# A change to a kernel

A Trainium2 kernel in raw Bass. Each change is traced through the code before it is run; then its result is given, and at the end why.

## The inputs

The reference program's inputs, by name, type and shape:

~~~text
x: float32 [8, 112, 256]
ctx_1024: float32 [8, 375, 256]
mask_Bx1xSxS2_ik1: int32 [8, 1, 112, 375]
L0_attn_Wa_w: float32 [256, 256]
L0_attn_Wa_b: float32 [256]
L0_attn_Wb_w: float32 [256, 256]
L0_attn_Wb_b: float32 [256]
L0_attn_Wo_w: float32 [256, 256]
L0_attn_Wo_b: float32 [256]
L0_attn_C_w: float32 [256, 256]
L0_attn_C_b: float32 [256]
L0_attn_ln_g: float32 [256]
L0_attn_ln_b: float32 [256]
L0_attn_f1_w: float32 [1024, 256]
L0_attn_f1_b: float32 [1024]
L0_attn_f2_w: float32 [256, 1024]
L0_attn_f2_b: float32 [256]
L0_attn_p_w: float32 [256, 256]
L0_attn_p_b: float32 [256]
L0_attn_head_weights: float32 [16]
L0_xattn_Wq: float32 [256, 256]
L0_xattn_bq: float32 [256]
L0_xattn_Wk: float32 [256, 256]
L0_xattn_bk: float32 [256]
L0_xattn_Wv: float32 [256, 256]
L0_xattn_bv: float32 [256]
L0_ffn_w_router: float32 [256, 8]
L0_ffn_w_gating: float32 [256, 8]
L0_ffn_w_gate: float32 [8, 256, 1024]
L0_ffn_w_up: float32 [8, 256, 1024]
L0_ffn_w_down: float32 [8, 1024, 256]
~~~

## The kernel

This version passes the check below. Parts that the changes do not touch are left out, as marked.

~~~python
import concourse.bass as bass
from concourse import mybir
from contextlib import ExitStack
F32 = mybir.dt.float32
F32R = mybir.dt.float32r
I32 = mybir.dt.int32
ALU = mybir.AluOpType
ACT = mybir.ActivationFunctionType
AX = mybir.AxisListType
B, S, D = 8, 112, 256
SK = 375
H, DH = 16, 16
P = 128
KB = D // P
T = B * S
HALF = T // 2
BH = B // 2
FF = 1024
NF = FF // P
E = 8
KT, NK = 125, 3
HH = H // KB
# ... lines 23 to 25 left out
MR = S + HH
VW = DH + 1
RING = 4
LEAD = RING - 1
LN_EPS = 1e-5
MASKED = -1e30
W_A, W_B, W_O, W_C, W_P, W_Q, W_K, W_V = range(8)
# ... lines 33 to 40 stand in the diff
UNDER_X3 = (2 * B * D + 4 * KB * T + BH * D + D + 6 * HALF + NF * D - BESIDE
            - (E * T + 5 * T + B * 2 * E + 4 * B + B * E + B + T))
LN3_PARTS = (slice(0, BH), slice(BH, B - 1), slice(B - 1, B))
LAG = 2
def decoder_layer(nc, x, context, mask, square, ff1, ff2, columns, rows, router, gate, up, down, constants, out):
    ctx = ExitStack()
    with ctx:
        def sb(name, shape, dt=F32, to=ctx):
            return to.enter_context(nc.sbuf_tensor(name, shape, dt))
        def sem(name):
            return ctx.enter_context(nc.semaphore(name))
        xs = sb("xs", [S, B, D])
        consts = sb("consts", [P, P + HG + HH])
        cols = sb("cols", [P, 18])
        rowv = sb("rowv", [KT, 7, D])
        wsq = sb("wsq", [P, 8, KB, D])
        wrt = sb("wrt", [P, KB, 2 * E])
# ... lines 58 to 66 left out
        w2hi = sb("w2hi", [P, 2, NF // 2 * D], F32R, to=ffw)
# ... lines 68 to 71 left out
        qhi, qlo = qhl[:, 0, :, :], qhl[:, 1, :, :]
        ident = consts[:, 0:P]
        headmask = consts[:, P:P + HG]
        rowmask = consts[:, P + HG:P + HG + HH]
        cw_dram = nc.dram_tensor("cw_dram", (E, T), F32, kind="Internal").ap()
        bank = ctx.enter_context(nc.psum_tensor("bank", [P, 8, 512], F32))
        one = ctx.enter_context(ExitStack())
        zt = sb("zt", [S, B, D], to=one)
        xn = sb("xn", [S, B, D], to=one)
        nT = sb("nT", [P, KB, T], to=one)
# ... lines 82 to 88 stand in the diff
        fT = sb("fT", [P, 2, HALF], to=one)
        fhi = sb("fhi", [P, 2, HALF], F32R, to=one)
        flo = sb("flo", [P, 2, HALF], F32R, to=one)
        w2lo = sb("w2lo", [P, 2, NF // 2 * D], F32R, to=one)
        one.close()
        two = ctx.enter_context(ExitStack())
        weighed = sb("weighed", [MR, KB, HH, S], F32R, to=two)
        prob = sb("prob", [KT, KB, NK, HH * S], to=two)
        qb = [[], []]
        for part in ("high", "low"):
            qb[1].append(sb(f"qb1_{part}", [P, NG, HG, S], F32R, to=two))
        osum = sb("osum", [S, H], to=two)
        orec = sb("orec", [S, H], to=two)
        att = sb("att", [S, H, DH], to=two)
        smaxT = sb("smaxT", [MR, KB, S], to=two)
        mbias = sb("mbias", [MR, 2, SK + 1], F32R, to=two)
        smax = sb("smax", [S, KB, MR], to=two)
# ... lines 106 to 111 stand in the diff
        cxt = sb("cxt", [P, 2, KB, SK], to=two)
        keys = sb("keys", [P, 2, NG, SK + 1], F32R, to=two)
        qboth = sb("qboth", [P, 2, NG, S], to=two)
        vs = sb("vs", [KT, 2, NK, H, VW], to=two)
        mask_in = sb("mask_in", [S, 2, SK], I32, to=two)
        some = sb("some", [S, 2, 1], to=two)
        two.close()
        three = ctx.enter_context(ExitStack())
        x3hi, x3lo = qhi, qlo
        cwb = sb("cwb", [P, E, T], to=three)
# ... lines 122 to 124 left out
        lg = sb("lg", [S, B, 2, E], to=three)
        lmax = sb("lmax", [S, B, 2], to=three)
        lsum = sb("lsum", [S, B, 2], to=three)
        cw = sb("cw", [S, B, E], to=three)
        cws = sb("cws", [S, B], to=three)
        cwT = sb("cwT", [E, T], to=three)
        sb("under_x3", [P, UNDER_X3], to=three)
        hlo = sb("hlo", [P, 2, T], F32R, to=three)
        yw = sb("yw", [P, KB, T], to=three)
        acc = sb("acc", [P, KB, T], to=three)
        three.close()
        in_x = [sem(f"in_x{n}") for n in range(2)]
        in_consts, in_rows, in_ab, in_oc, in_pq, in_kv, in_router = map(
            sem, ("in_consts", "in_rows", "in_ab", "in_oc", "in_pq", "in_kv", "in_router"))
        in_ff = [sem(f"in_ff{n}") for n in range(2)]
        in_ctx = [sem(f"in_ctx{n}") for n in range(2)]
        in_mask = [sem(f"in_mask{n}") for n in range(2)]
        in_w = [sem(f"in_w{n}") for n in range(2)]
        out_cw, in_cw, out_done = sem("out_cw"), sem("in_cw"), sem("out_done")
        var_ready, rstd_ready, norm_ready = sem("var_ready"), sem("rstd_ready"), sem("norm_ready")
        dve_step = sem("dve_step")
        pool_step = sem("pool_step")
        turned, turned_out = sem("turned"), sem("turned_out")
        ab_done, a_ready, b_ready, h_ready = sem("ab_done"), sem("a_ready"), sem("b_ready"), sem("h_ready")
        z_done, z_ready, zb_ready, u_ready = sem("z_done"), sem("z_ready"), sem("zb_ready"), sem("u_ready")
        ffw_hi, ffw_lo, u_split = sem("ffw_hi"), sem("ffw_lo"), sem("u_split")
        fhi_ready = sem("fhi_ready")
        f1_done, gelu_ready, f_split, f2_done, v_ready = (
            sem("f1_done"), sem("gelu_ready"), sem("f_split"), sem("f2_done"), sem("v_ready"))
        p_done, x1_ready, q_done, q_float, q_ready = (
            sem("p_done"), sem("x1_ready"), sem("q_done"), sem("q_float"), sem("q_ready"))
        kv_done, khi_ready, kv_out, mb_ready, mb_some = (
            sem("kv_done"), sem("khi_ready"), sem("kv_out"), sem("mb_ready"), sem("mb_some"))
        qboth_ready, qb_ready, s_done, max_ready = (
            sem("qboth_ready"), sem("qb_ready"), sem("s_done"), sem("max_ready"))
        maxT_done, maxT_out, weighed_ready = sem("maxT_done"), sem("maxT_out"), sem("weighed_ready")
        st_done, exp_done, pv_done, o_out, o_step = (
            sem("st_done"), sem("exp_done"), sem("pv_done"), sem("o_out"), sem("o_step"))
        att_consts = sem("att_consts")
        passed = sem("passed")
        x3_float, x3_split, lg_done, soft_exp, lg_ready, cw_ready, cwT_done, cwT_ready = map(
# ... lines 166 to 176 stand in the diff
            eng.wait_ge(s, count + started(s))
        def at_all(eng, *counts):
            for s, n in counts:
                at(eng, s, n)
                eng.sem_inc(passed, 1)
        def begin(eng, *sems):
            for s in sems:
                eng.sem_inc(s, started(s))
        def half(b):
            return slice(b * HALF, (b + 1) * HALF)
        def seq(b):
            return slice(b * S, (b + 1) * S)
        def pair(n):
            return bank[:, n:n + 2, 0:HALF]
# ... lines 191 to 206 left out
        def _(sp):
# ... lines 208 to 210 left out
            sp.dma_start(cols[:, :], columns).then_inc(in_consts, 16)
# ... lines 212 to 217 left out
            sp.dma_start(raw[:, 1, 0:NF * D], ff2.rearrange("p n d -> p (n d)")).then_inc(in_ff[1], 16)
            sp.dma_start(wsq[:, W_K:W_V + 1, :, :], square[:, W_K:W_V + 1, :, :]).then_inc(in_kv, 16)
            def load_experts(e, s):
                f = slice(s * FF // 2, (s + 1) * FF // 2)
                n = slice(s * NF // 2, (s + 1) * NF // 2)
# ... lines 223 to 231 left out
            sp.dma_start(wrt[:, :, :], router).then_inc(in_router, 16)
# ... lines 233 to 245 left out
            with sp.Fori(1, E) as e:
# ... lines 247 to 250 left out
            for n in range(4):
                sp.wait_ge(fin_out, n + 1)
# ... lines 253 to 255 left out
        def _(pool):
# ... lines 257 to 261 left out
            begin(pool, weighed_ready, acc_done)
# ... lines 263 to 274 left out
            def add_ln_b(h):
# ... lines 276 to 278 left out
                pool.tensor_tensor(zb[:, :, :], zt[:, h * BH:(h + 1) * BH, :],
                                   rowv[0:S, R_B, :].unsqueeze(1).to_broadcast([S, BH, D]), ALU.add)\
# ... lines 281 to 293 left out
            for f in range(2 * NF):
                hidden_low(f)
                if f == NF + 4:
                    rsqrt(2, 0)
            def spread(b, s, k):
                pool.wait_ge(qboth_ready, b + 1)
                for part, dst in enumerate(qb[s]):
# ... lines 301 to 304 left out
            def weigh_rows(b, k, first=False):
                at(pool, maxT_out, 2 * b + k + 1)
                if not first:
# ... lines 308 to 324 left out
            def split_low(e, n):
                at(pool, w_hi, 8 * e + n + 1)
                for what in range(3):
                    ins = pool.tensor_tensor(chunk(wlo, n % RING, what), raw_chunk(n // 4, n % 4, what),
# ... lines 329 to 331 left out
                for s in range(2):
                    attend(2 * i + s, s)
            attend(6, 0)
            rsqrt(3, 0)
            weigh_rows(B - 1, 1)
            rsqrt(3, 1, LN3_PARTS[1])
# ... lines 338 to 345 stand in the diff
            at(pool, o_out, B)
            link(pool.memset(acc[:, :, :], 0.0))
            for n in range(LEAD, NF):
                split_low(0, n)
# ... lines 350 to 365 stand in the diff
            def turn_out(n, dst):
                act.wait_ge(turned, n + 1)
                if TB[n][1] == TB[n][0] + 1:
                    ins = act.activation(dst, pair(TB[n][0]), ACT.Copy)
                else:
                    for k in range(KB):
# ... lines 372 to 380 stand in the diff
                                   bias=cols[:, C_A + m:C_A + m + 1]).then_inc(a_ready, 1)
            for n, hi in enumerate((w1hi, w2hi)):
                act.wait_ge(in_ff[n], 16)
                for c in range(2):
                    act.activation(hi[:, c, :], raw[:, n, c * FF:(c + 1) * FF], ACT.Copy).then_inc(ffw_hi, 1)
            def key_high(b, s, k, kbank=7):
                act.wait_ge(kv_done, 5 * b + k + 1)
                for i in range(2):
                    own = slice(i * GP, (i + 1) * GP)
                    ins = act.activation(keys[own, s, 2 * k + i, 0:SK], bank[own, kbank, 0:SK], ACT.Identity,
                                         bias=cols[own, C_K + k:C_K + k + 1])
# ... lines 392 to 394 left out
            turn_out(2, uT[:, :, half(0)])
            key_high(0, 0, 1, 6)
            def hidden_high(f):
                n = f % NF
# ... lines 399 to 401 left out
                act.activation(fT[:, f % 2, :], bank[:, f % 2, 0:HALF], ACT.Gelu,
                               bias=cols[:, C_F1 + n:C_F1 + n + 1]).then_inc(gelu_ready, 1)
# ... lines 404 to 407 left out
            for f in range(2 * NF):
                hidden_high(f)
                if f == 5:
                    turn_out(3, uT[:, :, half(1)])
                if f == NF + 6:
                    turn_out(4, nT[:, :, half(0)])
# ... lines 414 to 423 left out
            def max_out(b, k):
                at(act, maxT_done, 2 * b + k + 1)
                at(act, weighed_ready, 2 * (2 * b + k) - 2)
                act.activation(smaxT[:, k, :], bank[0:MR, 7, 0:S], ACT.Copy)\
                   .then_inc(maxT_out, 1)
            def exps(b, u):
                k, t = u // NK, u % NK
                at(act, st_done, 6 * b + u + 1)
                at(act, pv_done, 2 * b + k - 1)
                act.activation(prob[:, k, t, :].rearrange("p (g t) -> p g t", g=2),
                               bank[0:KT, 2 + 2 * (u % 2):4 + 2 * (u % 2), 0:HG * S], ACT.Exp).then_inc(exp_done, 1)
            act.wait_ge(q_ready, 1)
# ... lines 436 to 442 stand in the diff
                    act.wait_ge(in_w[n // 4], 48 * (e + 1))
                at(act, chunk_used, c + 1 - RING)
                for what in range(3):
                    ins = act.activation(chunk(whi, n % RING, what), raw_chunk(n // 4, n % 4, what), ACT.Copy)
                ins.then_inc(w_hi, 1)
            def attend(b, s, more):
# ... lines 449 to 461 left out
                if not more:
                    split_high(0, 1)
                    turn_out(6, x3T[:, :, half(0)])
                exps(b, 4)
                if more:
                    max_out(b + 1, 0)
                else:
                    split_high(0, 2)
                exps(b, 5)
# ... lines 471 to 476 stand in the diff
            act.wait_ge(lg_ready, 1)
            for j, scale in enumerate((1.0, GATE_SCALE)):
                act.activation(lg[:, :, j, :], lg[:, :, j, :], ACT.Exp, scale=scale).then_inc(soft_exp, 1)
            def silu(e, n):
                f = 8 * e + n
                act.wait_ge(g_done, f + 1)
# ... lines 483 to 485 left out
            def weights_out():
                act.wait_ge(cwT_done, 1)
                act.activation(cwT[:, :].rearrange("e (h t) -> e h t", h=2), bank[0:E, 6:8, 0:HALF], ACT.Copy)\
               .then_inc(cwT_ready, 1)
            def expert(e, more, first=False):
                for n in range(NF):
                    silu(e, n)
                    if first and n == 1:
                        weights_out()
                    if n < NF - LEAD:
                        split_high(e, n + LEAD)
                    elif more:
                        split_high(e + 1, n + LEAD - NF)
            expert(0, True, True)
            with act.Fori(1, E - 1) as e:
                expert(e, True)
            expert(E - 1, False)
        @block.vector
        def _(dve):
            count = [0]
            def did(ins):
                count[0] += 1
                ins.then_inc(dve_step, 1)
            def sync():
                dve.wait_ge(dve_step, count[0])
            begin(dve, kv_out, max_ready, o_out, h_float, h_split, y_out)
            def sequences(h, bs):
                return range(bs.start, bs.stop) if bs else range(h * BH, (h + 1) * BH)
            def statistics(ln, h, src, bs=None):
                bs = sequences(h, bs)
                for b in bs:
                    did(dve.bn_stats(stats[:, ln, b, :], src[:, b, :]))
                sync()
                for b in bs:
                    did(dve.bn_aggr(mv[:, ln, b, :], stats[:, ln, b, :]))
                sync()
                dve.tensor_scalar(var[:, ln, bs.start:bs.stop], mv[:, ln, bs.start:bs.stop, 1], LN_EPS, None,
                                  ALU.add).then_inc(var_ready, 1)
            def normalize(ln, h, src, dst, bs=None):
                dve.wait_ge(rstd_ready, 2 * ln + h + 1)
                for b in sequences(h, bs):
                    did(dve.tensor_scalar(dst[:, b, :], src[:, b, :], mv[:, ln, b, 0:1], rstd[:, ln, b:b + 1],
                                          ALU.subtract, ALU.mult))
                sync()
            for h in range(2):
                dve.wait_ge(in_x[h], 16)
                statistics(0, h, xs)
                normalize(0, h, xs, xn)
                dve.sem_inc(norm_ready, 1)
            dve.wait_ge(in_rows, 16)
            did(dve.tensor_tensor(bsum[:, :], rowv[0:S, R_C, :], rowv[0:S, R_O, :], ALU.add))
            did(dve.tensor_tensor(xs[:, :, :], xs[:, :, :],
                                  rowv[0:S, R_P, :].unsqueeze(1).to_broadcast([S, B, D]), ALU.add))
# ... lines 539 to 541 left out
            for h in range(2):
                for m in range(KB):
                    dve.wait_ge(ab_done, 4 * h + 2 + m + 1)
                    dve.tensor_scalar(bT[:, m, half(h)], bank[:, 4 + m, 0:HALF], cols[:, C_B + m:C_B + m + 1], None,
                                      ALU.add).then_inc(b_ready, 1)
                for m in range(KB):
                    dve.wait_ge(a_ready, 2 * h + m + 1)
                    first = aT[:, m, half(h)].rearrange("p (b t) -> p b t", b=BH)[:, :, 0:1]
                    did(dve.memset(first, 0.0))
                    sync()
                    dve.wait_ge(b_ready, 2 * h + m + 1)
                    dve.tensor_tensor_scan(hT[:, m, half(h)], aT[:, m, half(h)], bT[:, m, half(h)], 0.0,
                                           ALU.mult, ALU.add).then_inc(h_ready, 1)
            def key_low(b, s, k, kbank=7):
                dve.wait_ge(khi_ready, KB * b + k + 1)
                for i in range(2):
                    own, other = slice(i * GP, (i + 1) * GP), slice((1 - i) * GP, (2 - i) * GP)
                    ins = dve.scalar_tensor_tensor(
                        keys[other, s, 2 * k + i, 0:SK], bank[own, kbank, 0:SK], cols[own, C_K + k:C_K + k + 1],
                        keys[own, s, 2 * k + i, 0:SK].bitcast(F32), ALU.add, ALU.subtract)
                ins.then_inc(kv_out, 1)
            def values(b, s, t):
                dve.wait_ge(kv_done, 5 * b + KB + t + 1)
                dve.tensor_tensor(vs[:, s, t, :, 0:DH], bank[0:KT, 7, 0:D].rearrange("t (h d) -> t h d", h=H),
                                  rowv[:, R_V, :].rearrange("t (h d) -> t h d", h=H), ALU.add).then_inc(kv_out, 1)
            def z_of(h):
                for n in range(2):
                    dve.wait_ge(z_done, 2 * h + n + 1)
                    zs = slice(h * BH + 2 * n, h * BH + 2 * n + 2)
                    did(dve.tensor_tensor(zt[:, zs, :], bank[0:S, ZB[h] + n, :].rearrange("s (b d) -> s b d", b=2),
                                          bsum[:, :].unsqueeze(1).to_broadcast([S, 2, D]), ALU.add))
                sync()
                bs = slice(h * BH, (h + 1) * BH)
                did(dve.tensor_tensor(zt[:, bs, :], zt[:, bs, :],
# ... lines 576 to 578 left out
            def u_of(h):
                statistics(1, h, zt)
                for b in range(h * BH, (h + 1) * BH):
                    did(dve.scalar_tensor_tensor(xn[:, b, :], zt[:, b, :], mv[:, 1, b, 0:1], rowv[0:S, R_G, :],
                                                 ALU.subtract, ALU.mult))
                sync()
                dve.wait_ge(rstd_ready, 2 + h + 1)
                dve.wait_ge(zb_ready, h + 1)
                for b in range(h * BH, (h + 1) * BH):
                    ins = dve.scalar_tensor_tensor(xn[:, b, :], xn[:, b, :], rstd[:, 1, b:b + 1],
                                                   zb[:, b - h * BH, :], ALU.mult, ALU.add)
                ins.then_inc(u_ready, 1)
            def split_u(h):
                dve.wait_ge(turned_out, 2 + h + 1)
                did(dve.tensor_copy(uhi[:, :, half(h)], uT[:, :, half(h)]))
                sync()
                dve.tensor_tensor(ulo[:, :, half(h)], uT[:, :, half(h)], uhi[:, :, half(h)].bitcast(F32),
                                  ALU.subtract).then_inc(u_split, 1)
            def v_of(h):
                dve.wait_ge(f2_done, NF * (h + 1))
                for m in range(KB):
# ... lines 600 to 606 stand in the diff
                    did(dve.tensor_tensor(xs[:, xb, :], bank[0:S, PB[h] + n, :].rearrange("s (b d) -> s b d", b=2),
# ... lines 608 to 632 stand in the diff
            v_of(0)
            x1_of(0)
            query(0, 0)
            query(0, 1)
            split_q(0)
            def mask_bias(b, s, loads, first=False):
                dve.wait_ge(in_mask[s], loads)
                if not first:
# ... lines 641 to 647 left out
            def row_max(b, s, h):
                at_all(dve, (s_done, H * b + h + 2), (max_ready, H * b + h),
                       *([(maxT_done, 2 * (b - 1) + h // HH + 1)] if h % HH == 0 else []))
                for i in range(2):
                    dve.tensor_tensor_reduce(out=scored[:, i, :], in0=bank[0:S, i, 0:SK],
                                             in1=mbias[0:S, s, 0:SK].bitcast(F32), scale=1.0, scalar=3 * MASKED,
                                             op0=ALU.add, op1=ALU.max,
                                             accum_out=smax[:, h // HH, S + h % HH + i:S + h % HH + i + 1])\
                       .then_inc(max_ready, 1)
            def output(b, s):
                at(dve, pv_done, 2 * b + 2)
                o = bank[0:S, 6, 0:H * VW].rearrange("s (h v) -> s h v", h=H)
# ... lines 660 to 664 left out
                                  ALU.mult).then_inc(o_step, 1)
                dve.wait_ge(o_step, 3 * b + 3)
                xb = xs[:, bass.ds(b, 1), :].rearrange("s o d -> s (o d)")
                dve.tensor_tensor(xb, xb, att[:, :, :].rearrange("s h d -> s (h d)"), ALU.add).then_inc(o_out, 1)
            v_of(1)
            dve.tensor_copy(smax[:, :, 0:S], ident[0:S, 0:S].unsqueeze(1).to_broadcast([S, KB, S]))\
               .then_inc(att_consts, 1)
# ... lines 672 to 683 stand in the diff
                    row_max(b, s, h)
                if before:
                    output(b - 1, 1 - s)
                mask_bias(b + 1, 1 - s, loads)
                key_low(b + 1, 1 - s, 1)
                row_max(b + 1, 1 - s, 0)
                values(b + 1, 1 - s, 0)
                row_max(b + 1, 1 - s, 2)
                row_max(b + 1, 1 - s, 4)
                values(b + 1, 1 - s, 1)
# ... lines 694 to 699 stand in the diff
                    attend(b, s, True, 16 * (i + 2))
            def ln3(part):
                normalize(3, part, xs, x3, LN3_PARTS[part])
                dve.sem_inc(norm_ready, 1)
            def split_x3(h):
                dve.wait_ge(turned_out, 6 + h + 1)
                did(dve.tensor_copy(x3hi[:, :, half(h)], x3T[:, :, half(h)]))
                sync()
                dve.tensor_tensor(x3lo[:, :, half(h)], x3T[:, :, half(h)], x3hi[:, :, half(h)].bitcast(F32),
# ... lines 709 to 711 left out
            for h in range(HH, H, 2):
                row_max(B - 1, 1, h)
# ... lines 714 to 726 left out
            logits = bank[0:S, 4, 0:B * 2 * E].rearrange("s (b j e) -> s b j e", b=B, j=2)
            did(dve.tensor_reduce(lmax[:, :, :], logits, AX.X, ALU.max))
            sync()
            dve.tensor_tensor(lg[:, :, :, :].rearrange("s b j e -> s (b j) e"), logits.rearrange("s b j e -> s (b j) e"),
                              lmax[:, :, :].rearrange("s b j -> s (b j)").unsqueeze(2).to_broadcast([S, 2 * B, E]),
                              ALU.subtract).then_inc(lg_ready, 1)
            dve.wait_ge(soft_exp, 2)
            did(dve.tensor_reduce(lsum[:, :, :], lg[:, :, :, :], AX.X, ALU.add))
            sync()
            did(dve.reciprocal(lsum[:, :, :], lsum[:, :, :]))
            sync()
            did(dve.tensor_tensor(lg[:, :, :, :].rearrange("s b j e -> s (b j) e"),
                                  lg[:, :, :, :].rearrange("s b j e -> s (b j) e"),
                                  lsum[:, :, :].rearrange("s b j -> s (b j)").unsqueeze(2).to_broadcast([S, 2 * B, E]),
                                  ALU.mult))
            sync()
            did(dve.tensor_tensor(cw[:, :, :], lg[:, :, 0, :], lg[:, :, 1, :], ALU.mult))
            sync()
            did(dve.tensor_reduce(cws[:, :], cw[:, :, :], AX.X, ALU.add))
            sync()
            did(dve.tensor_scalar(cws[:, :], cws[:, :], 1e-9, None, ALU.add))
            sync()
            did(dve.reciprocal(cws[:, :], cws[:, :]))
            sync()
            dve.tensor_tensor(cw[:, :, :], cw[:, :, :], cws[:, :].unsqueeze(2).to_broadcast([S, B, E]),
                              ALU.mult).then_inc(cw_ready, 1)
            def hidden(e, n):
                f = 8 * e + n
                at(dve, silu_ready, f + 1)
                dve.wait_ge(u_done, f + 1)
                at(dve, h_split, f)
                dve.tensor_tensor(hid[:, :].rearrange("p (h t) -> p h t", h=2), pair(2),
                                  sg[:, n % 2, :].rearrange("p (h t) -> p h t", h=2), ALU.mult).then_inc(h_float, 1)
                at(dve, h_float, f + 1)
                at(dve, chunk_used, f - 1)
                dve.tensor_copy(hhi[:, n % 2, :], hid[:, :]).then_inc(hhi_ready, 1)
# ... lines 763 to 784 stand in the diff
                                  xs[:, 2 * n:2 * n + 2, :], ALU.add).then_inc(fin_out, 1)
        @block.tensor
        def _(pe):
            begin(pe, st_done, pv_done, maxT_done, chunk_used)
            mm = pe.matmul
            def turn(n, src, h, some=range(BH)):
                for k in range(KB):
                    for b in some:
                        ins = pe.transpose(bank[:, TB[n][k], b * S:(b + 1) * S],
                                           src[:, h * BH + b, k * P:(k + 1) * P], ident[0:S, 0:S])
# ... lines 795 to 803 stand in the diff
                for j, w in enumerate((W_A, W_B)):
                    for m in range(KB):
                        if h:
                            pe.wait_ge((a_ready, b_ready)[j], m + 1)
                        for k in range(KB):
# ... lines 809 to 814 stand in the diff
                pe.wait_ge(turned_out, 2)
                for b in range(BH):
                    o = bank[0:S, ZB[h] + b // 2, (b % 2) * D:(b % 2 + 1) * D]
                    for n, (src, w) in enumerate(((nT, W_O), (hT, W_C))):
                        for k in range(KB):
                            ins = mm(o, src[:, k, seq(h * BH + b)], wsq[:, w, k, :],
                                     start=(n, k) == (0, 0), stop=(n, k) == (1, KB - 1))
# ... lines 822 to 832 left out
            def ff_up(f):
                h, n = divmod(f, NF)
# ... lines 835 to 837 left out
                three_passes([bank[:, f % 2, 0:HALF]],
                             [[(w1hi[:, k, w], w1lo[:, k, w], uhi[:, k, half(h)], ulo[:, k, half(h)])
                               for k in range(KB)]]).then_inc(f1_done, 1)
            def ff_down(f):
                h, n = divmod(f, NF)
                pe.wait_ge(f_split, f + 1)
                for m in range(KB):
                    w = slice((n % 4) * D + m * P, (n % 4) * D + (m + 1) * P)
                    for i, (wt, a) in enumerate(((w2hi, fhi), (w2hi, flo), (w2lo, fhi))):
# ... lines 847 to 853 stand in the diff
                    for k in range(KB):
# ... lines 855 to 860 stand in the diff
            def query(h, m):
                pe.wait_ge(turned_out, 4 + h + 1)
                for k in range(KB):
                    ins = mm(bank[:, QB[h] + m, 0:HALF], wsq[:, W_Q, k, m * P:(m + 1) * P], nT[:, k, half(h)],
                             start=k == 0, stop=k == KB - 1)
                ins.then_inc(q_done, 1)
            def key_value(b, s, g, loads=None, turned_before=True, kbank=7):
# ... lines 868 to 872 left out
                for k in range(KB):
                    c = cxt[:, s, k, :]
                    if g < KB:
                        ins = mm(bank[:, kbank, 0:SK], wsq[:, W_K, k, g * P:(g + 1) * P], c,
                                 start=k == 0, stop=k == KB - 1)
                    else:
                        t = g - KB
                        ins = mm(bank[0:KT, 7, 0:D], c[:, t * KT:(t + 1) * KT], wsq[:, W_V, k, :],
# ... lines 881 to 885 left out
            turn(2, xn, 0)
# ... lines 887 to 889 left out
            for f in range(2 * NF + LAG):
                if f == NF:
                    pe.wait_ge(u_split, 2)
                if f < 2 * NF:
# ... lines 894 to 897 left out
                    key_value(0, 0, f - 1, None, False)
                if f == 5:
                    pe.wait_ge(u_ready, 2)
                    turn(3, xn, 1)
                if f == NF + LAG:
                    pe.wait_ge(in_pq, 16)
# ... lines 904 to 913 stand in the diff
                    at(pe, qb_ready, 8 * b + h // HH * 4 + 2)
                at(pe, max_ready, H * b + h - 1)
                g, j = h // HG, h % HG
                mm(bank[0:S, h % 2, 0:SK + 1], qb[s][0][:, g, j, :], keys[:, s, g, :], start=True, stop=True)\
                    .then_inc(s_done, 1)
            def turn_max(b, k, last=False):
                at(pe, max_ready, H * b + HH * (k + 1))
                at(pe, kv_out, 5 * b + 5 + (k == 1 and not last))
                pe.transpose(bank[0:MR, 7, 0:S], smax[:, k, :], ident[0:S, 0:S])\
                  .then_inc(maxT_done, 1)
            def scores_t(b, s, u, i):
# ... lines 925 to 930 left out
                o = bank[0:KT, 2 + 2 * (u % 2) + i, 0:HG * S]
# ... lines 932 to 940 left out
            def weighted(b, s, k, heads):
                if heads[0] == 0:
                    at(pe, exp_done, 6 * b + 3 * k + 3)
                    if k == 0:
                        at(pe, o_out, b)
                        at(pe, kv_out, 5 * b + 5)
                for j in heads:
                    h = k * HH + j
                    for t in range(NK):
                        ins = mm(bank[0:S, 6, h * VW:(h + 1) * VW], prob[:, k, t, j * S:(j + 1) * S],
                                 vs[:, s, t, h, :], start=t == 0, stop=t == NK - 1)
                if heads[-1] == HH - 1:
# ... lines 953 to 967 stand in the diff
                    score(b, s, h + 1)
                def next_pair(h):
                    if more:
                        score(b + 1, 1 - s, h)
                        score(b + 1, 1 - s, h + 1)
                def next_group(g):
                    if more:
                        key_value(b + 1, 1 - s, g, loads if g == 0 else None)
                def former(*heads):
                    if before:
                        weighted(b - 1, 1 - s, 1, heads)
                def now(*heads):
                    weighted(b, s, 0, heads)
# ... lines 981 to 1004 left out
                if not more:
                    pe.wait_ge(norm_ready, 5)
                    turn(6, x3, 0)
# ... lines 1008 to 1026 left out
                scores_t(b, s, 5, 1)
            attend(0, 0, False, True, 16)
            with pe.Fori(0, 3) as i:
                for s in (1, 0):
                    b = 2 * i + 1 if s else 2 * i + 2
                    attend(b, s, True, True, 16 * (i + 2))
            attend(7, 1, True, False, None)
# ... lines 1034 to 1040 stand in the diff
                        ins = mm(bank[0:S, 4, b * 2 * E:(b + 1) * 2 * E], x3T[:, k, seq(b)], wrt[:, k, :],
                                 start=k == 0, stop=k == KB - 1)
                if h:
                    ins.then_inc(lg_done, 1)
            def gate_up(e, n, j, halves=(0, 1)):
                f = 8 * e + n
                if halves[0] == 0:
# ... lines 1048 to 1053 left out
                ins = three_passes([bank[:, 2 * j + h, 0:HALF] for h in halves],
                                   [[(wh[:, k, :], wl[:, k, :], x3hi[:, k, half(h)], x3lo[:, k, half(h)])
# ... lines 1056 to 1058 left out
            def expert_down(e, n, first=False):
                at(pe, h_split, 8 * e + n + 1)
                if n == 0:
                    at(pe, y_out, KB * e)
                wh, wl = chunk(whi, n % RING, 2), chunk(wlo, n % RING, 2)
                for m in range(KB):
                    if first and m == 1:
                        pe.wait_ge(cwT_ready, 1)
                    ms = slice(m * P, (m + 1) * P)
                    for h in range(2):
                        for i, (w, a) in enumerate(((wh, hhi), (wh, hlo), (wl, hhi))):
                            ins = mm(bank[:, 4 + 2 * m + h, 0:HALF], w[:, ms], a[:, n % 2, half(h)],
                                     start=n == 0 and i == 0, stop=n == NF - 1 and i == 2)
                ins.then_inc(chunk_used, 1)
            def expert(e):
                for n in range(NF):
                    gate_up(e, n, 0)
# ... lines 1076 to 1088 stand in the diff
            gates(1)
            pe.wait_ge(x3_split, 2)
            gate_up(0, 0, 0, (1,))
            gate_up(0, 0, 1, (1,))
            for n in range(1, NF):
                gate_up(0, n, 0)
                gate_up(0, n, 1)
                if n == 1:
                    pe.wait_ge(cw_ready, 1)
                    for b in range(B):
                        ins = pe.transpose(bank[0:E, 6 + b // BH, (b % BH) * S:(b % BH + 1) * S],
# ... lines 1100 to 1111 stand in the diff
                ins.then_inc(fin_done, 1)
def kernel(**inputs):
    import numpy as np
    import concourse.bacc as bacc
    from concourse.bass_utils import run_bass_kernel_spmd
    def get(name):
# ... lines 1118 to 1130 left out
    maxima = (np.arange(P)[:, None] < S) | (np.arange(P)[:, None] - S == np.arange(HH)[None, :])
# ... lines 1132 to 1153 left out
~~~

## The check

Each version is built for the chip and then run in the instruction-level simulator with its race detector on. The run must end, and the outputs must be finite and agree with the reference within bounds. A version can fail by a data race, a semaphore race, a deadlock, NaN or inf, wrong values, a read of memory that it has not written, or a refusal by the build. The simulator fills memory that was never written with NaN and refuses most reads of bytes that still belong to an earlier tile.

## Change 1, to the kernel above

~~~diff
--- before.py
+++ after.py
@@ -33,8 +33,8 @@
 C_A, C_B, C_Q, C_K, C_F1, C_F2 = 0, 2, 4, 6, 8, 16
 R_C, R_O, R_HEAD, R_G, R_B, R_P, R_V = range(7)
 GATE_SCALE = 10.0 / (1.0 + 1.4901161193847656e-08)
-TB = ((0, 1), (6, 7), (4, 5), (2, 3), (6, 7), (4, 5), (0, 1), (7, 1))
-ZB, FB, PB, QB = (0, 2), (4, 2), (4, 2), (4, 2)
+TB = ((0, 1), (6, 7), (4, 5), (2, 3), (6, 7), (2, 3), (0, 1), (7, 1))
+ZB, FB, PB, QB = (0, 2), (4, 2), (4, 2), (4, 4)
 BESIDE = (2 * B * D + 4 * KB * T + BH * D + D + 6 * HALF + NF * D
           - (KB * HH * S + KB * NK * HH * S + 2 * NG * HG * S + 2 * H + H * DH
              + 2 * (SK + 1) + KB * MR + 2 * SK + KB * S + B * D + KB * T))
@@ -82,7 +82,7 @@
         aT = sb("aT", [P, KB, T], to=one)
         bT = sb("bT", [P, KB, T], to=one)
         hT = sb("hT", [P, KB, T], to=one)
-        uT, qf = aT, bT
+        uT = aT
         uhi, ulo = qhi, qlo
         zb = sb("zb", [S, BH, D], to=one)
         bsum = sb("bsum", [S, D], to=one)
@@ -106,6 +106,7 @@
         scored = sb("scored", [S, 2, SK], to=two)
         x3 = sb("x3", [S, B, D], to=two)
         x3T = sb("x3T", [P, KB, T], to=two)
+        qf = (bT, x3T)
         sb("beside", [P, BESIDE], to=two)
         for part in ("high", "low"):
             qb[0].append(sb(f"qb0_{part}", [P, NG, HG, S], F32R, to=two))
@@ -166,11 +167,11 @@
             sem, ("x3_float", "x3_split", "lg_done", "soft_exp", "lg_ready", "cw_ready", "cwT_done", "cwT_ready"))
         w_hi, w_lo, g_done, u_done, silu_ready, h_float, hhi_ready, h_split = map(
             sem, ("w_hi", "w_lo", "g_done", "u_done", "silu_ready", "h_float", "hhi_ready", "h_split"))
-        chunk_used, y_out, acc_done, fin_done, fin_out = map(
-            sem, ("chunk_used", "y_out", "acc_done", "fin_done", "fin_out"))
+        chunk_used, y_out, acc_done, last_added, fin_done, fin_out = map(
+            sem, ("chunk_used", "y_out", "acc_done", "last_added", "fin_done", "fin_out"))
         START = ((st_done, 4), (kv_out, 1), (max_ready, 2), (exp_done, 2), (pv_done, 2), (o_out, 1),
                  (maxT_done, 1), (maxT_out, 2), (weighed_ready, 4), (chunk_used, RING), (silu_ready, 1), (h_float, 2), (h_split, 1),
-                 (y_out, 1), (acc_done, 1))
+                 (y_out, 1), (acc_done, 3))
         def started(s):
             return sum(n for other, n in START if other is s)
         def at(eng, s, count):
@@ -338,8 +339,8 @@
             for n in range(LEAD):
                 split_low(0, n)
             rsqrt(3, 2, LN3_PARTS[2])
-            def accumulate(e):
-                for m in range(KB):
+            def accumulate(e, blocks=range(KB)):
+                for m in blocks:
                     at(pool, y_out, KB * e + m + 1)
                     at(pool, acc_done, KB * e + m)
                     pool.tensor_tensor(acc[:, m, :], acc[:, m, :], yw[:, m, :], ALU.add).then_inc(acc_done, 1)
@@ -350,16 +351,17 @@
             for n in range(LEAD):
                 split_low(1, n)
             def expert(e, more):
-                accumulate(e - 1)
                 for n in range(LEAD, NF):
                     split_low(e, n)
+                    if n == LEAD:
+                        accumulate(e - 1)
                 if more:
                     for n in range(LEAD):
                         split_low(e + 1, n)
             with pool.Fori(1, E - 1) as e:
                 expert(e, True)
             expert(E - 1, False)
-            accumulate(E - 1)
+            accumulate(E - 1, (0,))
         @block.scalar
         def _(act):
             begin(act, exp_done, maxT_out, silu_ready)
@@ -372,9 +374,10 @@
                         ins = act.activation(dst[:, k, :], bank[:, TB[n][k], 0:HALF], ACT.Copy)
                 ins.then_inc(turned_out, 1)
             turn_out(0, nT[:, :, half(0)])
-            turn_out(1, nT[:, :, half(1)])
             act.wait_ge(in_consts, 32)
             for h in range(2):
+                if h:
+                    turn_out(1, nT[:, :, half(1)])
                 for m in range(KB):
                     act.wait_ge(ab_done, 4 * h + m + 1)
                     act.activation(aT[:, m, half(h)], bank[:, 2 + m, 0:HALF], ACT.Tanh,
@@ -436,7 +439,6 @@
             first_both(0)
             turn_out(5, nT[:, :, half(1)])
             max_out(0, 0)
-            act.wait_ge(q_ready, 2)
             def split_high(e, n):
                 c = 8 * e + n
                 if n % 4 == 0:
@@ -471,6 +473,7 @@
             with act.Fori(0, 3) as i:
                 for s in range(2):
                     attend(2 * i + s, s, True)
+                act.wait_ge(q_ready, 2)
             attend(6, 0, True)
             attend(7, 1, False)
             turn_out(7, x3T[:, :, half(1)])
@@ -600,7 +603,7 @@
                     dve.scalar_tensor_tensor(hT[:, m, half(h)], bank[:, FB[h] + m, 0:HALF],
                                              cols[:, C_F2 + m:C_F2 + m + 1], uT[:, m, half(h)],
                                              ALU.add, ALU.add).then_inc(v_ready, 1)
-            def x1_of(h):
+            def x1_of(h, between=None):
                 for n in range(2):
                     dve.wait_ge(p_done, 2 * h + n + 1)
                     xb = slice(h * BH + 2 * n, h * BH + 2 * n + 2)
@@ -608,25 +611,27 @@
                                           xs[:, xb, :], ALU.add))
                 sync()
                 statistics(2, h, xs)
+                if between:
+                    between()
                 normalize(2, h, xs, xn)
                 dve.sem_inc(norm_ready, 1)
             def query(h, m):
                 dve.wait_ge(q_done, 2 * h + m + 1)
-                dve.tensor_scalar(qf[:, m, half(h)], bank[:, QB[h] + m, 0:HALF], cols[:, C_Q + m:C_Q + m + 1],
+                dve.tensor_scalar(qf[h][:, m, half(h)], bank[:, QB[h] + m, 0:HALF], cols[:, C_Q + m:C_Q + m + 1],
                                   float(DH) ** -0.5, ALU.add, ALU.mult).then_inc(q_float, 1)
             def split_q(h):
                 dve.wait_ge(q_float, 2 * h + 2)
-                did(dve.tensor_copy(qhi[:, :, half(h)], qf[:, :, half(h)]))
+                did(dve.tensor_copy(qhi[:, :, half(h)], qf[h][:, :, half(h)]))
                 sync()
-                dve.tensor_tensor(qlo[:, :, half(h)], qf[:, :, half(h)], qhi[:, :, half(h)].bitcast(F32),
+                dve.tensor_tensor(qlo[:, :, half(h)], qf[h][:, :, half(h)], qhi[:, :, half(h)].bitcast(F32),
                                   ALU.subtract).then_inc(q_ready, 1)
             z_of(0)
             u_of(0)
             z_of(1)
             split_u(0)
+            u_of(1)
             key_low(0, 0, 0)
             key_low(0, 0, 1, 6)
-            u_of(1)
             for t in range(NK):
                 values(0, 0, t)
             split_u(1)
@@ -672,12 +677,12 @@
             dve.memset(mbias[96:MR, :, :].bitcast(F32), -1.0).then_inc(att_consts, 1)
             dve.wait_ge(att_consts, 4)
             mask_bias(0, 0, 16, True)
-            x1_of(1)
-            for n, h in enumerate(range(0, HH, 2)):
-                row_max(0, 0, h)
-                if n in (1, 2):
-                    query(1, n - 1)
-            split_q(1)
+            row_max(0, 0, 0)
+            x1_of(1, lambda: row_max(0, 0, 2))
+            row_max(0, 0, 4)
+            row_max(0, 0, 6)
+            query(1, 0)
+            query(1, 1)
             def attend(b, s, before, loads):
                 key_low(b + 1, 1 - s, 0)
                 for h in (8, 10, 12, 14):
@@ -694,6 +699,7 @@
                 row_max(b + 1, 1 - s, 6)
                 values(b + 1, 1 - s, 2)
             attend(0, 0, False, 16)
+            split_q(1)
             with dve.Fori(0, 3) as i:
                 for s in (1, 0):
                     b = 2 * i + 1 if s else 2 * i + 2
@@ -763,22 +769,24 @@
                 dve.wait_ge(hhi_ready, f + 1)
                 dve.tensor_tensor(hlo[:, n % 2, :], hid[:, :], hhi[:, n % 2, :].bitcast(F32),
                                   ALU.subtract).then_inc(h_split, 1)
-            def weigh(e, first=False):
+            def weigh(e):
                 at(dve, chunk_used, 8 * e + 8)
                 for m in range(KB):
-                    if not first:
-                        at(dve, acc_done, KB * (e - 1) + m + 1)
+                    at(dve, acc_done, KB * (e - 1) + m + 1)
                     dve.tensor_tensor(yw[:, m, :].rearrange("p (h t) -> p h t", h=2), pair(4 + 2 * m),
                                       cwb[:, bass.ds(e, 1), :].rearrange("p o (h t) -> p (o h) t", h=2),
                                       ALU.mult).then_inc(y_out, 1)
             for n in range(NF):
                 hidden(0, n)
             dve.wait_ge(in_cw, 16)
-            weigh(0, True)
             with dve.Fori(1, E) as e:
-                for n in range(NF):
+                hidden(e, 0)
+                weigh(e - 1)
+                for n in range(1, NF):
                     hidden(e, n)
-                weigh(e)
+            weigh(E - 1)
+            at(dve, y_out, KB * E)
+            dve.tensor_tensor(acc[:, 1, :], acc[:, 1, :], yw[:, 1, :], ALU.add).then_inc(last_added, 1)
             for n in range(4):
                 dve.wait_ge(fin_done, n + 1)
                 dve.tensor_tensor(xs[:, 2 * n:2 * n + 2, :], bank[0:S, n, :].rearrange("s (b d) -> s b d", b=2),
@@ -795,9 +803,8 @@
                 if some[-1] == BH - 1:
                     ins.then_inc(turned, 1)
             pe.wait_ge(in_consts, 32)
-            for h in range(2):
-                pe.wait_ge(norm_ready, h + 1)
-                turn(h, xn, h)
+            pe.wait_ge(norm_ready, 1)
+            turn(0, xn, 0)
             pe.wait_ge(in_ab, 16)
             for h in range(2):
                 pe.wait_ge(turned_out, h + 1)
@@ -809,6 +816,9 @@
                             ins = mm(bank[:, 2 + 2 * j + m, 0:HALF], wsq[:, w, k, m * P:(m + 1) * P],
                                      nT[:, k, half(h)], start=k == 0, stop=k == KB - 1)
                         ins.then_inc(ab_done, 1)
+                    if (h, j) == (0, 0):
+                        pe.wait_ge(norm_ready, 2)
+                        turn(1, xn, 1)
             pe.wait_ge(in_oc, 16)
             for h in range(2):
                 pe.wait_ge(h_ready, 2 * h + 2)
@@ -847,7 +857,7 @@
                         ins = mm(bank[:, FB[h] + m, 0:HALF], wt[:, n // 4, w], a[:, f % 2, :],
                                  start=n == 0 and i == 0, stop=n == NF - 1 and i == 2)
                 ins.then_inc(f2_done, 1)
-            def p_of(h):
+            def p_of(h, between=None):
                 pe.wait_ge(v_ready, 2 * h + 2)
                 for b in range(BH):
                     o = bank[0:S, PB[h] + b // 2, (b % 2) * D:(b % 2 + 1) * D]
@@ -855,6 +865,8 @@
                         ins = mm(o, hT[:, k, seq(h * BH + b)], wsq[:, W_P, k, :], start=k == 0, stop=k == KB - 1)
                     if b % 2:
                         ins.then_inc(p_done, 1)
+                        if between:
+                            between(b // 2)
             def turn_x1(h):
                 pe.wait_ge(norm_ready, 2 + h + 1)
                 turn(4 + h, xn, h)
@@ -904,10 +916,8 @@
                     p_of(0)
                 if f == NF + 6:
                     turn_x1(0)
-                if f == 2 * NF:
-                    query(0, 0)
-                    query(0, 1)
-            p_of(1)
+                if f >= 2 * NF - 1 and f < 2 * NF + 1:
+                    query(0, f - 2 * NF + 1)
             def score(b, s, h):
                 if h % HH == 0:
                     at(pe, kv_out, 5 * b + 1 + h // HH)
@@ -953,15 +963,17 @@
                     ins.then_inc(pv_done, 1)
             pe.wait_ge(att_consts, 4)
             pe.wait_ge(mb_ready, 1)
-            for n, h in enumerate(range(0, HH, 2)):
+            def first_pair(h):
                 score(0, 0, h)
                 score(0, 0, h + 1)
-                if n == 0:
-                    turn_x1(1)
-                if n in (1, 2):
-                    query(1, n - 1)
+            p_of(1, lambda n: first_pair(2 * n))
+            first_pair(4)
+            turn_x1(1)
+            first_pair(6)
             turn_max(0, 0)
-            pe.wait_ge(q_ready, 2)
+            query(1, 0)
+            query(1, 1)
+            pe.wait_ge(q_float, 4)
             def attend(b, s, before, more, loads):
                 def pair(h):
                     score(b, s, h)
@@ -1034,7 +1046,6 @@
             pe.wait_ge(norm_ready, 6)
             pe.wait_ge(turned_out, 7)
             turn(7, x3, 1, range(BH - 1))
-            weighted(7, 1, 1, range(HH))
             def gates(h):
                 for b in range(h * BH, (h + 1) * BH):
                     for k in range(KB):
@@ -1076,13 +1087,15 @@
                     gate_up(e, n, 1)
                     if n:
                         expert_down(e, n - 1)
-                expert_down(e, NF - 1)
-            pe.wait_ge(in_router, 16)
-            pe.wait_ge(turned_out, 7)
-            gates(0)
+                    else:
+                        expert_down(e - 1, NF - 1)
             pe.wait_ge(x3_split, 1)
             gate_up(0, 0, 0, (0,))
+            weighted(7, 1, 1, range(0, 4))
             gate_up(0, 0, 1, (0,))
+            weighted(7, 1, 1, range(4, HH))
+            pe.wait_ge(in_router, 16)
+            gates(0)
             pe.wait_ge(norm_ready, 7)
             turn(7, x3, 1, range(BH - 1, BH))
             pe.wait_ge(turned_out, 8)
@@ -1100,12 +1113,15 @@
                                            cw[:, b, :], ident[0:S, 0:S])
                     ins.then_inc(cwT_done, 1)
                 expert_down(0, n - 1, n == 1)
-            expert_down(0, NF - 1)
             with pe.Fori(1, E) as e:
                 expert(e)
+            expert_down(E - 1, NF - 1)
             for n in range(4):
                 for m in range(KB):
-                    at(pe, acc_done, KB * (E - 1) + m + 1)
+                    if m == 0:
+                        at(pe, acc_done, KB * (E - 1) + 1)
+                    else:
+                        pe.wait_ge(last_added, 1)
                     for b in range(2):
                         ins = pe.transpose(bank[0:S, n, b * D + m * P:b * D + (m + 1) * P],
                                            acc[:, m, seq(2 * n + b)], ident)
~~~

### Trace

1. Hunks in order.
   - TB[5] moves to banks (2,3). QB[1] moves to 4.
   - qf becomes (bT, x3T).
   - `last_added` is new and START gives acc_done 3.
   - Pool accumulates after `split_low(e, 3)`, and at the end only block 0.
   - ACT moves turn_out(1) into h=1 and moves the `q_ready` 2 wait into its loop.
   - DVE: x1_of takes a callback, query/split_q use qf[h], u_of(1) moves ahead of key_low, the first row_max calls are reordered, split_q(1) follows attend(0), weigh(e-1) follows hidden(e,0), and DVE adds acc block 1.
   - PE: turn(1) sits between the j blocks, p_of takes a callback, query(0) is spread over f=15 and 16, the first scores interleave with p_of(1), weighted(7,1,1) is split and moved, and expert_down(e-1,7) enters the next expert.

2. Start. PE does turn(0), then ab_done 1..2 for h=0, then norm_ready 2 and turn(1) into banks 6,7. ACT needs ab_done 1 and 2 for its tanh, then turn_out(1). DVE normalizes both halves without waiting on PE. PE's h=1 waits for turned_out 2, which ACT reaches. No cycle.

3. Does `u_of(1)` before key_low starve PE? It needs rstd_ready 4 and zb_ready 2 from Pool. Pool's printed f loop holds only rsqrt(2,0), so the others sit outside it; their exact lines are left out. u_of(1) takes nothing that key_low makes, and PE's f==5 wait for u_ready 2 is only served sooner.

4. query(0,m) runs at f=15 and 16, banks 4 and 5. It waits for turned_out 5. ACT reaches turn_out(4) after hidden_high(14), whose ff_up(14) is already issued, and PE's turn_x1(0) is at f=14. The open FB[1] groups are in banks 2,3. Banks 4,5 were last read by x1_of(0), ahead of norm_ready 3. Clear.

5. Does qf[1]=x3T lie over live bytes? In 4-byte words within `one`: zt 0, xn 2048, nT 4096, aT 5888, bT 7680, hT 9472, zb 11264, bsum 12288, fT 12544, fhi 13440, flo 14336, w2lo 15232 to 17280. In `two`, with NG*HG=16: weighed 0, prob 1792, qb1 7168, osum 10752, att 10784, smaxT 11040, mbias 11264, smax 12016, scored 12256, x3 13008, x3T 15056 to 16848. Half 1 of x3T is 15504..15952 and 16400..16848, all inside w2lo. ff_down is its reader; query(1) on PE follows every ff_down, PE matmuls complete in program order as the Trainium skill's TensorE page says, and DVE waits for q_done 3 and 4. turn_out(6) writes only half 0, and turn_out(7) comes much later. Closed.

6. Early row_max writes scored (12256..13006) over the end of zb, bsum and fT. DVE has passed `f2_done` 16 in v_of(1), so the gelu products were consumed. zb was last read by DVE's own u_of(1), and bsum is DVE's own and finished.

7. hT is now read by p_of(1) beside scores, while qb1_low covers 8960..10752. Can Pool write qb[1] early? It needs qboth_ready 2. ACT's printed order is first_both(0), turn_out(5), max_out(0,0), then attend; turn_out(5) needs turned 6, which PE raises after p_of(1). smaxT over the end of hT has the same cover. qb1 over bT is covered by q_ready 1, since only half 0 still uses bT.

8. First scores by hand. PE: p_done 3, scores 0,1, p_done 4, scores 2,3 (the latter need max_ready 1 and 2), scores 4,5, turn_x1(1), scores 6,7, turn_max, query(1).
   - DVE: row_max(0) on s_done 2; adds on p_done 3,4; statistics; row_max(2) on s_done 4; normalize; norm_ready 4; row_max(4) on s_done 6; row_max(6); query(1) on q_done 3,4. These advance alternately.
   - One condition is unseen: Pool must spread what the first scores need of sequence 0 before rsqrt(2,1) waits for var_ready 6. Those calls are left out. q_ready 1 precedes the second half's statistics, which fits that order, but it cannot be read here.

9. Banks. turn(5) into 2,3 follows norm_ready 4, after x1_of(1) read them. turn_out(5) takes pair(2). query(1) writes 4,5 after turned_out 6; DVE's query(0) reads were observed by its q_float 2 wait before it raised norm_ready 4. scores_t uses 2..5 after `pe.wait_ge(q_float, 4)`, and query(1) waited for turned_out 6. prob over xn and nT is written only after those scores.

10. split_q(1) follows DVE attend(0), so q_ready 2 arrives there. ACT waits after attends 0 and 1, before anything for sequence 4. DVE attend(0) needs sequences 0 and 1 only, which ACT's attends supply without that wait. uhi shares qhi, but ff_up ended long before.

11. Tail of attention. gate_up(0,0,0,(0,)) writes bank 0 after x3_split 1, past turn_out(6). weighted heads 0..3 wait for exp_done 48 before gate_up writes bank 2 and gates writes bank 4. Heads 4..7 raise pv_done. The removed turned_out 7 wait stands earlier, before turn(7). PE now needs x3_split 1 before finishing pv_done 16, so DVE must split half 0 before output(7). DVE lines 714 to 726 are left out; turn_out(6) precedes ACT's exps(7,4), so that placement is plausible but unseen.

12. Experts, e=1: PE gate_up(8), down(7) gives chunk_used 8, gate_up(9), then down(8) waits for y_out 2. DVE hidden(1,0) needs chunk_used 7, then weigh(0) needs chunk_used 8 and acc_done counts -1 and 0, thresholds 2 and 3, met by `begin`. hhi slot 0 was last read by down(6), slot 1 by down(7). ACT split_high(1,3) needs chunk_used 8, available after down(7). Pool split_low(1,3), then accumulate(0) on y_out 1,2. A middle trip e=4 has weigh(3) waiting for acc_done 5,6, made by accumulate(2) in trip 3. No cycle.

13. End. weigh(7) block 1 waits for acc_done count 14, covering Pool's last write of acc block 1. DVE waits for y_out 16, adds, and raises last_added. Pool adds block 0 for count 15. PE waits for 15 and last_added 1. yw and acc are SBUF, legal for DVE. cwb index e-1 runs 0..6, then 7. Banks 0..3 are free after down(7,7) waited for h_split 64.

14. No printed line yields a race or cycle. The riskiest access is qf[1] over w2lo, closed by q_done 3 and 4. The remaining doubt is a deadlock through the unseen Pool or DVE order. The forecast is a pass.

Verdict before the run: it passes the check (chance of passing: 82 in 100).

### Result

The version passed the check.

## Why change 1 passed

A near version deadlocked:

~~~text
DeadlockException: Deadlock detected!
simulate(): machine quiescent with 35 timeline(s) still parked — deadlock:
  core 0 I-110: parked on SemWait { wait: SyncWait { sync_type: semaphore, id: 149, ant_name: Some("kv_done"), wait_mode: sem_ge_reg, wait_value: None, wait_reg: Some("SP_tmp_107") }, receive_overhead_ns: 0 }
  core 0 I-1399: parked on SemWait { wait: SyncWait { sync_type: semaphore, id: 150, ant_name: Some("khi_ready"), wait_mode: sem_ge_imm, wait_value: Some(3), wait_reg: None }, receive_overhead_ns: 7 }
[cut]
~~~

From that version to this one:

~~~diff
--- before.py
+++ after.py
@@ -471,8 +471,8 @@
                     split_high(0, 2)
                 exps(b, 5)
-            act.wait_ge(q_ready, 2)
             with act.Fori(0, 3) as i:
                 for s in range(2):
                     attend(2 * i + s, s, True)
+                act.wait_ge(q_ready, 2)
             attend(6, 0, True)
             attend(7, 1, False)
~~~

The most fragile place is the moved wait for the second half of the queries. DVE now runs `split_q(1)`, which makes `q_ready` 2, only after `attend(0, 0, False, 16)`. That call opens with `key_low(b + 1, 1 - s, 0)`, so `dve.wait_ge(khi_ready, KB * b + k + 1)` asks for 2·1 + 0 + 1 = 3. The third `khi_ready` belongs to sequence 1's keys. ACT's body for it is left out, but the near run places it behind the disputed wait.

The near version had `act.wait_ge(q_ready, 2)` before the ACT loop, ahead of ACT's attend(0). ACT would wait for `split_q(1)`, while DVE before `split_q(1)` waited for ACT. The message shows a wait on `khi_ready` with immediate 3, most likely DVE's. The SP wait on `kv_done` is likely a consequence. The ACT wait itself is not in the part of the message shown.

Here the wait stands at the end of the loop body. ACT issues attends 0 and 1 first, DVE reaches `split_q(1)`, and the wait still precedes attend(2). Later trips find the value already at 2. The rule comes from the code and the message: a wait must not precede, on its own queue, work that the awaited increment depends on.

On a chip. No chip run of this version is shown, and a pass in the simulator leaves that open.

The trace in hindsight. The forecast was right. Step 10 decided it: it places the ACT wait after attends 0 and 1 and notes that DVE attend(0) is supplied without it. The near run confirms that this placement matters. The recounts agree: x3T half 1 at 15504..15952 and 16400..16848 inside w2lo, `exp_done` 48, `chunk_used` 7 and 8, and `acc_done` 14 and 15. Step 14 called qf[1] over w2lo the riskiest access and left the deadlock as a remaining doubt; the near run shows the wait order was the tighter spot. Steps 3, 8 and 11 rested partly on left-out Pool or DVE lines; the pass settles their deadlock doubts for the simulator only.

To carry over. When a producer step such as `split_q(1)` is moved later on one engine, list what that engine must now wait for first, and check that every consumer's wait stands after the work on its own queue that feeds those waits.
